# A change to a kernel

A Trainium2 kernel in raw Bass. Each change is traced through the code before it is run; then its result is given, and at the end why.

## The inputs

The reference program's inputs, by name, type and shape:

~~~text
L0_attn_x: float32 [4, 512, 128]
L0_attn_Wqa: float32 [128, 64]
L0_attn_Wqb: float32 [64, 128]
L0_attn_Wkva: float32 [128, 32]
L0_attn_Wkvb: float32 [32, 64]
L0_attn_Wout: float32 [128, 128]
L0_attn_bout: float32 [128]
L0_ffn_wi: float32 [512, 128]
L0_ffn_bi: float32 [512]
L0_ffn_wo: float32 [128, 512]
L0_ffn_bo: float32 [128]
L0_ffn_lora_A: float32 [8, 16, 128]
L0_ffn_lora_B: float32 [8, 512, 16]
L0_ffn_gate_w: float32 [8, 128]
L0_ffn_gate_b: float32 [8]
~~~

## The kernel

This version passes the check below. Parts that the changes do not touch are left out, as marked.

~~~python
from contextlib import ExitStack
import concourse.bass as bass
from concourse import mybir
ALU = mybir.AluOpType
ACT = mybir.ActivationFunctionType
AX = mybir.AxisListType
F32 = mybir.dt.float32
BF16 = mybir.dt.bfloat16
P = 128
LN_EPS = 1e-5
MASKED = -1e30
SLOTS = 8
MAX_ROW = 48
NPOS = 11
# ... lines 15 to 25 stand in the diff
def max_at(n, g, p):
    if p < MAX_UNITS - MAX_LEAD:
# ... lines 28 to 43 left out
def bass_preln_attention_moe_lora(nc: bass.Bass, x, w_q, w_kv, w_big, rows, tables, y):
    B, _, T, E = x.shape
    S = T * P
    D = 8
    H = E // D
    G = 4
    HG = H // G
    HK = H + G
    QL = w_q.shape[0]
    KVL = w_kv.shape[0]
    NE = 8
    R = P // NE
    FC = 4
    QKV = (HK + G) * D
    SCALE = float(D) ** -0.5
    assert S == 512 and E == P and HG == 4 and T == 4
    with ExitStack() as ctx:
        def sb(name, shape, dt=F32):
            return ctx.enter_context(nc.sbuf_tensor(name, shape, dt))
        def sem(name):
            return ctx.enter_context(nc.semaphore(name))
        wq_in = sb("wq_in", [QL, 2 * P])
        wkv_in = sb("wkv_in", [KVL, P + 2 * G * D])
        wbig = sb("wbig", [P, w_big.shape[1]])
        o = 0
# ... lines 69 to 76 stand in the diff
        bout_row, bo_row, gate_b_row = row_sb[:, 0:E], row_sb[:, E:2 * E], row_sb[:, 2 * E:2 * E + NE]
        tab_sb = sb("tab_sb", [P, 2 * T * D + NE])
        cos_t = tab_sb[:, 0:T * D].rearrange("p (t o d) -> p t o d", t=T, o=1)
        sin_t = tab_sb[:, T * D:2 * T * D].rearrange("p (t o d) -> p t o d", t=T, o=1)
        rank_row = tab_sb[:, 2 * T * D:2 * T * D + NE]
# ... lines 82 to 94 left out
        xn1_t = sb("xn1_t", [P, S])
# ... lines 96 to 98 left out
        rq = sb("rq", [P, T * H, D])
        rk = sb("rk", [P, T * G, D])
        rest_q = sb("rest_q", [P, T * H, D])
        rest_k = sb("rest_k", [P, T * G, D])
        q_parts = sb("q_parts", [P, T * H, SLOTS * D], BF16)
        k_parts = sb("k_parts", [P, T * G, 2, SLOTS * D], BF16)
        q_t = sb("q_t", [P, G, 2, S], BF16)
        k_t = sb("k_t", [P, G, 2, S], BF16)
        v_aug = sb("v_aug", [P, T, G, 32])
# ... lines 108 to 114 left out
        att = sb("att", [P, T, H, D])
        x_res = sb("x_res", [P, T, E])
        x_bias = sb("x_bias", [P, T, E])
        att_t = sb("att_t", [P, S])
        x1 = sb("x1", [P, T, E])
# ... lines 120 to 123 left out
        xn2 = sb("xn2", [P, T, E])
        xn2_t = sb("xn2_t", [P, S])
        logit = sb("logit", [P, T, NE])
        lmax = sb("lmax", [P, T])
# ... lines 128 to 138 stand in the diff
        hot_d = sb("hot_d", [P, T, NE])
        u = sb("u", [P, S])
        u1 = sb("u1", [P, T, NE, R])
        ud = sb("ud", [P, T, NE, R])
# ... lines 143 to 146 left out
        ffn = sb("ffn", [P, T, E])
# ... lines 148 to 150 left out
        sc_ps = ctx.enter_context(nc.psum_tensor("sc_ps", [P, 2, S], F32))
        pv_ps = ctx.enter_context(nc.psum_tensor("pv_ps", [P, S], F32))
# ... lines 153 to 158 stand in the diff
        tab_in = sem("tab_in")
        big_in = sem("big_in")
# ... lines 161 to 170 left out
        f_full = [sem("f_full0"), sem("f_full1")]
        passed = sem("passed")
        x1_done = sem("x1_done")
        logit_read = sem("logit_read")
        u_copied = sem("u_copied")
# ... lines 176 to 182 left out
        att_done = sem("att_done")
# ... lines 184 to 190 left out
        parts_done = sem("parts_done")
# ... lines 192 to 197 left out
        att_t_done = sem("att_t_done")
        stats2 = sem("stats2")
        rstd2_done = sem("rstd2_done")
        xn2_done = sem("xn2_done")
        xn2t_done = sem("xn2t_done")
# ... lines 203 to 209 left out
        ffn_done = sem("ffn_done")
        y_done = sem("y_done")
# ... lines 212 to 217 stand in the diff
        c_att = sem("c_att")
        c_ffn = sem("c_ffn")
        c_pool = sem("c_pool")
        c_pool2 = sem("c_pool2")
        HEAD_START = [(stats2, 1), (hid_done, FC), (ffn_done, 1), (y_done, 1), (y_out, 16)]
        block = ctx.enter_context(nc.Block())
        def a_jobs(first, last):
            jobs = []
            for g in range(G):
                if not (last and g >= 2):
                    jobs += [("q_t", g), ("k_t", g)]
                if g == 2 and not first:
# ... lines 230 to 232 left out
                if not (first and g == 0):
# ... lines 234 to 239 left out
        def a_index(b, name, g=0):
            if isinstance(b, int) and b < 0:
                return PRO_JOBS.index((name, g))
            if isinstance(b, int) and b == B:
                return a_index(B - 1, "out_t", 3) + 1 + LAST_JOBS.index((name, g))
            first, last = isinstance(b, int) and b == 0, isinstance(b, int) and b == B - 1
            k = a_jobs(first, last).index((name, g))
            if first:
                return len(PRO_JOBS) + k
            return (b - 1) * len(a_jobs(False, False)) + (len(PRO_JOBS) + len(a_jobs(True, False)) + k)
        def a_previous(b, name, g=0):
            if isinstance(b, int) and b < 0:
# ... lines 252 to 255 left out
            if isinstance(b, int) and b == B:
                k = LAST_JOBS.index((name, g))
                return [a_reader("out_t", 4 * B - 2), a_reader("out_t", 4 * B - 1), (ut_done, 2 * B - 1)][k]
            jobs = a_jobs(isinstance(b, int) and b == 0, isinstance(b, int) and b == B - 1)
            k = jobs.index((name, g))
            if k == 0:
                return a_reader("out_t", 4 * b - 2) if not isinstance(b, int) or b else a_reader("max_t", 0)
            before, at = jobs[k - 1]
            if before in ("u1_t", "ud_t"):
                return ut_done, 2 * b - 1 if before == "u1_t" else 2 * b
# ... lines 266 to 274 stand in the diff
            bank = f_bank(name)
            if name in F_PREP[bank]:
                ffns = 0 if isinstance(b, int) and b < 2 else b - 2
                preps, k = b, F_PREP[bank].index(name)
            else:
                ffns, k = b, F_FFN[bank].index(name)
                preps = min(b + 3, B) if isinstance(b, int) else b + 3
            return bank, len(F_FFN[bank]) * ffns + (len(F_PREP[bank]) * preps + k)
        def f_previous(b, name):
            bank = f_bank(name)
            if name in F_PREP[bank]:
                k = F_PREP[bank].index(name)
                if k > 0:
                    return [f_reader(b, F_PREP[bank][k - 1])]
                if isinstance(b, int) and b == 0:
                    return []
                if isinstance(b, int) and b == 1:
# ... lines 292 to 300 stand in the diff
            if name[0] == "c":
                if name[-1] == "+":
                    return hid_done, FC * (b + 1) + int(name[1]) + 1
# ... lines 304 to 310 stand in the diff
        def wait_apart(eng, semaphore, value):
            eng.wait_ge(semaphore, value)
            if not isinstance(value, int):
                eng.sem_inc(passed, 1)
        def rotation(t0, t1):
            both = raw[:, t0:t1, 0:HK * D].rearrange("p t (h d) -> p t h d", d=D)
            a, b, cos, sin = (v[:, t0:t1] for v in (rot_a, rot_b, cos_t, sin_t))
            n, h = t1 - t0, D // 2
            return [(a, both, cos.to_broadcast([P, n, HK, D])),
                    (b[:, :, :, 0:h], both[:, :, :, h:D], sin[:, :, :, 0:h].to_broadcast([P, n, HK, h])),
                    (b[:, :, :, h:D], both[:, :, :, 0:h], sin[:, :, :, h:D].to_broadcast([P, n, HK, h]))]
        def rotation_sums(t0, t1):
            return [(rq[:, t0 * H:t1 * H, :].rearrange("p (t h) d -> p t h d", h=H),
                     rot_a[:, t0:t1, 0:H, :], rot_b[:, t0:t1, 0:H, :]),
                    (rk[:, t0 * G:t1 * G, :].rearrange("p (t h) d -> p t h d", h=G),
                     rot_a[:, t0:t1, H:HK, :], rot_b[:, t0:t1, H:HK, :])]
        @block.sync
        def _(sp):
# ... lines 329 to 332 left out
            sp.dma_start(wbig[:, :], w_big).then_inc(big_in, 16)
            sp.dma_start(row_sb[:, :], rows.to_broadcast([P, 2 * E + NE])).then_inc(big_in, 16)
# ... lines 335 to 348 left out
            def step(b, first=False, last=False, load=True):
                for g in range(G):
# ... lines 351 to 354 left out
                    if not (last and g == 3):
                        max_rows(4 * b + g + 1, (g + 1) % G)
                    if g == 3 and not first:
# ... lines 358 to 360 left out
            step(0, first=True)
            with sp.Fori(1, B - 2) as b:
                step(b)
            step(B - 2, load=False)
            step(B - 1, last=True, load=False)
            store(B - 1)
            sp.wait_ge(y_out, 16 * (B + 1))
        @block.gpsimd
        def _(pool):
# ... lines 370 to 393 left out
            def rstd(stats, n, var, ve, out, chain, k, ready):
                wait_apart(pool, stats, n)
                nc.gpsimd.tensor_scalar(ve[:, :], var[:, :, 1], LN_EPS, None, ALU.add).then_inc(chain, 1)
                pool.wait_ge(chain, k)
# ... lines 398 to 408 stand in the diff
                for out, in0, in1 in rotation_sums(0, T):
                    last = nc.gpsimd.tensor_tensor(out, in0, in1, ALU.add)
                last.then_inc(rope_done, 1)
            def split_rests(b):
                pool.wait_ge(high_done, 2 * b + 1)
                nc.gpsimd.tensor_tensor(rest_q[:, :, :], rq[:, :, :], q_slots[:, :, 0, :], ALU.subtract)\
                  .then_inc(rest_done, 1)
                pool.wait_ge(high_done, 2 * b + 2)
                nc.gpsimd.tensor_tensor(rest_k[:, :, :], rk[:, :, :], k_slots[:, :, 0, 2, :], ALU.subtract)\
# ... lines 418 to 434 left out
            def add_out_bias(b):
# ... lines 436 to 438 left out
                nc.gpsimd.tensor_tensor(x_bias[:, :, :], x_res[:, :, :],
                                        bout_row.rearrange("p (o d) -> p o d", o=1).to_broadcast([P, T, E]),
                                        ALU.add).then_inc(bias_added, 1)
            def rstd2_of(b):
                rstd(stats2, b + 2, mv2, ve2, rstd2, c_pool2, b + 1, rstd2_done)
            def step(b, first=False, last=False):
                for g in range(G):
# ... lines 446 to 453 stand in the diff
                    if g == 0 and not first:
                        values(b, 3, 4)
                        add_out_bias(b - 1)
                    if g == 1 and not last:
                        split_rests(b + 1)
# ... lines 459 to 466 stand in the diff
            setup_others()
            pool.wait_ge(tab_in, 16)
            values(0, 0, 3)
            values(0, 3, 4)
            step(0, first=True)
            with pool.Fori(1, B - 1) as b:
                step(b)
            step(B - 1, last=True)
            add_out_bias(B - 1)
            rstd2_of(B - 1)
        @block.scalar
        def _(act):
            def a_read(b, name, g=0):
                act.wait_ge(a_full, a_index(b, name, g) + 1)
            def raw_copy(b, j):
                bank, k = f_use(b, f"qkv{j}")
                act.wait_ge(f_full[bank], k + 1)
# ... lines 484 to 486 left out
                nc.scalar.activation(raw[:, 2 * j:2 * j + 2, :],
                                     f_ps[:, bank, 0:2 * QKV].rearrange("p (t c) -> p t c", t=2), ACT.Copy)\
                  .then_inc(raw_done, 1)
            def k_t_copy(n, step, slot, g):
                a_read(step, "k_t", slot)
                wait_from(act, sc_full, EXP_UNITS * (n - 3))
                nc.scalar.activation(k_t[0:64, g, 0, :], a_bf[0:64, 0:S], ACT.Copy)
                nc.scalar.activation(k_t[64:P, g, 1, :], a_bf[64:P, 0:S], ACT.Copy).then_inc(kt_done, 1)
            def max_t_copy(n, step, slot):
                a_read(step, "max_t", slot)
                wait_from(act, max_rows_in, 32 * n)
                nc.scalar.activation(max_t[:, :, :], a_bf[0:6, :].rearrange("p (a q) -> p a q", a=2), ACT.Copy)\
# ... lines 499 to 504 left out
                  .then_inc(exp_done, 1)
            def o_copy(n):
# ... lines 507 to 512 stand in the diff
                nc.scalar.activation(out[:, :], f_ps[:, bank, :], ACT.Copy).then_inc(ready, 1)
            def a_copy(b, name, out):
                a_read(b + 1, name)
                nc.scalar.activation(out[:, :], a_ps[:, :], ACT.Copy).then_inc(ut_done, 1)
            def router_exp(b):
                act.wait_ge(logit_done, b + 1)
                nc.scalar.activation(ex[:, :, :], logit[:, :, :], ACT.Exp).then_inc(ex_done, 1)
            def relu(b, c):
                bank, k = f_use(b, f"c{c}")
                act.wait_ge(f_full[bank], k + 1)
                act.wait_ge(hid_done, FC * (b + 1))
# ... lines 524 to 535 stand in the diff
                    a_copy(b, "ud_t", ud_t)
                if (g, p) in RELU_AT:
                    relu(b, RELU_AT.index((g, p)))
            def step(b, first=False, last=False):
                for g in range(G):
                    n = 4 * b + g
# ... lines 542 to 548 stand in the diff
                        if g == 0 and p == 5 and not last:
                            f_copy(b + 1, "xn1_t", xn1_t, xn1t_done)
# ... lines 551 to 567 stand in the diff
            max_t_copy(0, -1, 0)
            act.wait_ge(big_in, 32)
            step(0, first=True)
            with act.Fori(1, B - 1) as b:
                step(b)
            step(B - 1, last=True)
            o_copy(4 * B - 1)
            for g in range(G):
                for p in range(NPOS):
                    ffn_task(B - 1, g, p)
        @block.vector
        def _(dve):
            def norm_stats(xs, st, mv, chain, k, ready):
# ... lines 581 to 586 left out
                last.then_inc(ready, 1)
            def normalise(xs, mv, rs, out, tiles, ready):
                for t in tiles:
                    last = nc.vector.tensor_scalar(out[:, t, :], xs[:, t, :], mv[:, t, 0:1], rs[:, t:t + 1],
                                                   ALU.subtract, ALU.mult)
                if t == T - 1:
                    last.then_inc(ready, 1)
# ... lines 594 to 600 left out
            def rotate_first(j):
                dve.wait_ge(raw_done, j + 1)
                dve.wait_ge(tab_in, 16)
                for out, in0, in1 in rotation(2 * j, 2 * j + 2):
                    last = nc.vector.tensor_tensor(out, in0, in1, ALU.mult)
                last.then_inc(c_rotate, 1)
                dve.wait_ge(c_rotate, j + 1)
                for out, in0, in1 in rotation_sums(2 * j, 2 * j + 2):
                    last = nc.vector.tensor_tensor(out, in0, in1, ALU.add)
                if j == 1:
                    last.then_inc(rope_done, 1)
# ... lines 612 to 625 stand in the diff
                dve.wait_ge(high_done, 2)
# ... lines 627 to 649 stand in the diff
                nc.vector.tensor_copy(q_t[:, g, :, :].rearrange("p a q -> p (a q)"), a_bf[:, :])\
                  .then_inc(qt_done, 1)
            def max_unit(n, g, k):
                t, h0, nh, width = max_place(k)
# ... lines 654 to 656 left out
                src = max_ps[:, (g + k) % 2, 0:nh * width].rearrange("p (h k) -> p h k", h=nh)
                nc.vector.tensor_reduce(neg_max[:, t, h0:h0 + nh], src, AX.X, ALU.max, negate=True)\
                  .then_inc(max_done, 1)
            def split_max(n):
# ... lines 661 to 664 left out
                nc.vector.tensor_tensor(max_rest[:, :, :], neg_max[:, :, :], max_parts[:, :, :, 0], ALU.subtract)\
# ... lines 666 to 669 left out
                nc.vector.tensor_tensor(max_parts[:, :, :, 2], max_rest[:, :, :], max_parts[:, :, :, 1], ALU.subtract)\
                  .then_inc(max_parts_done, 1)
            def normalise_att(n, b, step, slot, g):
                dve.wait_ge(a_full, a_index(step, "out_t", slot) + 1)
                v = a_ps[:, :].rearrange("p (t h d) -> p t h d", t=T, h=HG)
                nc.vector.reciprocal(rcp[:, :, :], v[:, :, :, D]).then_inc(c_att, 1)
                dve.wait_ge(c_att, n + 1)
                if g == 0:
                    wait_from(dve, att_t_done, b)
                nc.vector.tensor_tensor(att[:, :, HG * g:HG * g + HG, :], v[:, :, :, 0:D],
                                        rcp[:, :, :].rearrange("p t (h o) -> p t h o", o=1)
                                        .to_broadcast([P, T, HG, D]), ALU.mult).then_inc(att_done, 1)
            def att_t_copy(b):
                bank, k = f_use(b, "att_t")
                dve.wait_ge(f_full[bank], k + 1)
                nc.vector.tensor_copy(att_t[:, :], f_ps[:, bank, :]).then_inc(att_t_done, 1)
            def residual(b):
                bank, k = f_use(b, "x1")
                dve.wait_ge(f_full[bank], k + 1)
                dve.wait_ge(bias_added, b + 1)
                dve.wait_ge(y_done, b + 1)
                nc.vector.tensor_tensor(x1[:, :, :], f_ps[:, bank, :].rearrange("p (t d) -> p t d", t=T),
                                        x_bias[:, :, :], ALU.add).then_inc(x1_done, 1)
            def stats2_of(b):
                dve.wait_ge(x1_done, b + 1)
                norm_stats(x1, st2, mv2, c_ffn, (ROUTER_CHAIN + 1) * b + 1, stats2)
            def normalise2(b, half):
                dve.wait_ge(rstd2_done, b + 1)
# ... lines 698 to 714 stand in the diff
                linked(b, 1)
                nc.vector.tensor_tensor(logit[:, :, :], logit[:, :, :], over(lmax), ALU.subtract)\
# ... lines 717 to 750 stand in the diff
                if expert == 0:
                    linked(b, 6)
                else:
                    dve.wait_ge(hot_done, b + 1)
                out, hot = ((u1, hot1), (ud, hot_d))[expert]
                nc.vector.tensor_tensor(out[:, :, :, :], u[:, :].rearrange("p (t e r) -> p t e r", t=T, e=NE),
                                        hot[:, :, :].rearrange("p t (e o) -> p t e o", o=1)
                                        .to_broadcast([P, T, NE, R]), ALU.mult).then_inc(u_done, 1)
            def hidden(b, c):
                bank, k = f_use(b, f"c{c}+")
                dve.wait_ge(f_full[bank], k + 1)
                nc.vector.scalar_tensor_tensor(out=hid[:, c, :], in0=f_ps[:, bank, :], scalar=neg_bi[:, c:c + 1],
                                               in1=relu1[:, c, :], op0=ALU.max, op1=ALU.add).then_inc(hid_done, 1)
            def add_out_const(b):
                bank, k = f_use(b, "ffn")
                dve.wait_ge(f_full[bank], k + 1)
                nc.vector.tensor_tensor(ffn[:, :, :], f_ps[:, bank, :].rearrange("p (t d) -> p t d", t=T),
                                        out_const[:, :].rearrange("p (o d) -> p o d", o=1).to_broadcast([P, T, E]),
                                        ALU.add).then_inc(ffn_done, 1)
            def output(b):
                dve.wait_ge(ffn_done, b + 2)
                dve.wait_ge(y_out, 16 * (b + 1))
                for t in range(T):
                    last = nc.vector.scalar_tensor_tensor(out=y_sb[:, t, :], in0=ffn[:, t, :], scalar=gate[:, t:t + 1],
# ... lines 775 to 789 stand in the diff
                    task(b, *args)
                if (g, p) in HIDDEN_AT:
                    hidden(b, HIDDEN_AT.index((g, p)))
# ... lines 793 to 796 left out
            def step(b, first=False, last=False):
                for g in range(G):
                    n = 4 * b + g
                    for p in range(NPOS):
# ... lines 801 to 807 left out
                        if p == 0 and not (last and g >= 2):
                            q_t_copy(n + 2, b, g, (g + 2) % G)
                        if p == (9 if g else 5) and not (first and g == 0):
                            normalise_att(n - 1, b if g else b - 1, b, g, (g - 1) % G)
                        if not last and (g, p) in PREP_AT:
                            task, *args = PREP_AT[g, p]
# ... lines 814 to 822 stand in the diff
            nc.vector.memset(q_parts[:, :, MAX_ROW:], 0.0)
            nc.vector.memset(k_parts[:, :, :, MAX_ROW:MAX_ROW + 3], 1.0)
# ... lines 825 to 838 left out
            nc.vector.tensor_scalar(neg_bi[:, :], bi, -1.0, None, ALU.mult)
            dve.wait_ge(const_ps, 1)
            nc.vector.scalar_tensor_tensor(out=out_const[:, :], in0=bo_row, scalar=2.0, in1=max_ps[:, 1, 0:E],
                                           op0=ALU.mult, op1=ALU.add).then_inc(const_done, 1)
# ... lines 843 to 849 left out
            step(0, first=True)
            with dve.Fori(1, B - 1) as b:
                step(b)
            step(B - 1, last=True)
            normalise_att(4 * B - 1, B - 1, B, 0, 3)
            for g in range(G):
                for p in range(NPOS):
                    ffn_task(B - 1, g, p)
        @block.tensor
        def _(pe):
            def a_write(step, name, g=0):
                wait_from(pe, *a_previous(step, name, g))
            def f_write(b, name):
                for semaphore, value in f_previous(b, name):
                    pe.wait_ge(semaphore, value)
                return f_bank(name)
            def project(b, j):
                bank = f_write(b, f"qkv{j}")
                pe.wait_ge(xn1t_done, b + 1)
                for i in range(2):
                    t = 2 * j + i
                    last = nc.tensor.matmul(f_ps[:, bank, i * QKV:(i + 1) * QKV], xn1_t[:, t * P:(t + 1) * P], wqkv[:, :],
                                            start=True, stop=True)
                last.then_inc(f_full[bank], 1)
            def xn1_transpose(b):
                f_transpose(b, "xn1_t", lambda t: xn1[:, t, :], xn1_done, b + 1)
# ... lines 876 to 881 stand in the diff
                        last = nc.tensor.transpose(a_bf[:, pp * S + t * P:pp * S + (t + 1) * P],
                                                   q_parts[:, h:h + 2, :].rearrange("p h r -> p (h r)"), ident_b[:, :])
# ... lines 884 to 890 stand in the diff
                last.then_inc(a_full, 1)
            def max_unit(n, g, k):
                t, h0, nh, width = max_place(k)
# ... lines 894 to 897 left out
                bank = max_ps[:, (g + k) % 2, 0:nh * width].rearrange("p (h k) -> p h k", h=nh)
                for i in range(nh):
                    h = h0 + i
                    nc.tensor.matmul(bank[:, i, :], q_t[:, g, h // 2, t * P:(t + 1) * P], k_t[:, g, h % 2, 0:width],
                                     start=i == 0, stop=False, skip_group_check=True)
                nc.tensor.matmul(bank[:, :, width - P:width], ident_b[:, :], mask_b[:, 0:nh, :],
# ... lines 904 to 921 left out
            def weigh_values(n, b, g, k):
                j = (0, 1, 3, 2)[k]
                if k == 0:
                    wait_from(pe, o_copied, n)
                    pe.wait_ge(v_done, 2 * b + (2 if g == G - 1 else 1))
# ... lines 927 to 940 left out
            def f_transpose(b, name, src, ready, value):
                bank = f_write(b, name)
                pe.wait_ge(ready, value)
# ... lines 944 to 954 stand in the diff
                a_write(b + 1, name)
                pe.wait_ge(u_done, ready)
# ... lines 957 to 960 left out
            def base(b, c):
                bank = f_write(b, f"c{c}")
                nc.tensor.matmul(f_ps[:, bank, :], wi_t[:, c, :], xn2_t[:, :], start=True, stop=False, skip_group_check=True)
            def first_expert(b, c):
                bank = f_bank(f"c{c}")
                pe.wait_ge(ut_done, 2 * b + 1)
                nc.tensor.matmul(f_ps[:, bank, :], lb_t[:, c, :], u1_t[:, :], start=False, stop=False,
                                 skip_group_check=True).then_inc(f_full[bank], 1)
            def second_expert(b, c):
                bank = f_write(b, f"c{c}+")
                pe.wait_ge(ut_done, 2 * b + 2)
                nc.tensor.matmul(f_ps[:, bank, :], lb_t[:, c, :], ud_t[:, :], start=False, stop=True,
                                 skip_group_check=True).then_inc(f_full[bank], 1)
            def down(b, t):
                if t == 0:
                    f_write(b, "ffn")
                    pe.wait_ge(hid_done, FC * (b + 2))
                bank, _ = f_use(b, "ffn")
                for c in range(FC):
                    last = nc.tensor.matmul(f_ps[:, bank, t * P:(t + 1) * P], hid[:, c, t * P:(t + 1) * P],
                                            wo_t[:, c, :], start=c == 0, stop=c == FC - 1)
# ... lines 982 to 999 stand in the diff
                        base(b, c)
                    if (g, p) == FIRST_AT[c]:
                        first_expert(b, c)
                    if (g, p) == SECOND_AT[c]:
# ... lines 1004 to 1006 left out
            def step(b, first=False, last=False):
                for g in range(G):
                    n = 4 * b + g
                    for p in range(NPOS):
                        if p == (9 if g else 5) and not (first and g == 0):
# ... lines 1012 to 1017 left out
                        if p < T and not (first and g == 0):
                            weigh_values(n - 1, b if g else b - 1, (g - 1) % G, p)
# ... lines 1020 to 1026 stand in the diff
                        if g == 0 and not last:
                            if p == 4:
# ... lines 1029 to 1033 left out
                        if not first:
# ... lines 1035 to 1045 left out
            for c in range(FC):
                last = nc.tensor.matmul(max_ps[:, 1, 0:E], bi[:, c:c + 1].to_broadcast([P, P]), wo_t[:, c, :],
# ... lines 1048 to 1064 left out
            step(0, first=True)
            with pe.Fori(1, B - 1) as b:
                step(b)
            step(B - 1, last=True)
            for k in range(T):
                weigh_values(4 * B - 1, B - 1, G - 1, k)
            out_transpose(4 * B - 1, B, 0)
            for g in range(G):
                for p in range(NPOS):
                    ffn_task(B - 1, g, p)
def kernel(**inputs):
# ... lines 1076 to 1080 left out
    B, S, E = x.shape
    T = S // P
    G, D = 4, 8
    H = E // D
    NE, R, _ = w["L0_ffn_lora_A"].shape
    F = w["L0_ffn_wi"].shape[0]
    FC = F // P
    halves = np.array([2 * i + c for c in range(2) for i in range(D // 2)])
    q_cols = np.concatenate([h * D + halves for h in range(H)])
    k_cols = np.concatenate([(g * D + halves) * 2 for g in range(G)])
    v_cols = np.arange(G * D) * 2 + 1
# ... lines 1092 to 1097 left out
    rank = np.tile(np.arange(NE, 0, -1, dtype=np.float32), (P, 1))
# ... lines 1099 to 1121 left out
~~~

## The check

Each version is built for the chip and then run in the instruction-level simulator with its race detector on. The run must end, and the outputs must be finite and agree with the reference within bounds. A version can fail by a data race, a semaphore race, a deadlock, NaN or inf, wrong values, a read of memory that it has not written, or a refusal by the build. The simulator fills memory that was never written with NaN and refuses most reads of bytes that still belong to an earlier tile. The race detector takes semaphore waits and drains, with what follows from them, as order. Queue order serves between TensorE's matmuls and transposes, except in the row-tile case below; on another engine it does not order a compute instruction's write after an earlier compute instruction's read, whatever the distance. It also counts as data races, when nothing orders them, two engines on one PSUM bank and 32-partition quadrant, reads included; two matmuls from different row tiles of one tiling mode into one bank and quadrant; and two Pool instructions in which different Q7 cores both read or both write the same 16 partitions, the cores being counted from each operand's start partition. A wait on an engine's compute instruction covers its earlier compute instructions. Most reads of SBUF or PSUM bytes last written under another tensor's name are refused, padding included.

## Change 1, to the kernel above

~~~diff
--- before.py
+++ after.py
@@ -15,11 +15,11 @@
 MAX_UNITS = 11
 EXP_UNITS = 10
 MAX_LEAD = 6
-BASE_AT = [(1, 8), (1, 9), (2, 9), (2, 10)]
+BASE_AT = [(1, 8), (1, 7), (2, 9), (2, 10)]
 FIRST_AT = [(2, 4), (2, 5), (2, 9), (2, 10)]
 RELU_AT = [(2, 5), (2, 6), (2, 10), (3, 0)]
-SECOND_AT = [(2, 7), (2, 7), (3, 0), (3, 1)]
-HIDDEN_AT = [(2, 8), (2, 9), (3, 1), (3, 2)]
+SECOND_AT = [(2, 6), (2, 7), (3, 0), (3, 1)]
+HIDDEN_AT = [(2, 7), (2, 8), (3, 1), (3, 2)]
 DOWN_AT = [(3, 3), (3, 4), (3, 5), (3, 6)]
 SETUP_IDENT = 3
 SETUP = 9
@@ -69,8 +69,7 @@
         wi_t = wbig[:, o:o + FC * P].rearrange("p (c f) -> p c f", c=FC); o += FC * P
         lb_t = wbig[:, o:o + FC * P].rearrange("p (c f) -> p c f", c=FC); o += FC * P
         wo_t = wbig[:, o:o + FC * P].rearrange("p (c d) -> p c d", c=FC); o += FC * P
-        la_t = wbig[:, o:o + P]; o += P
-        gate_t = wbig[:, o:o + NE]; o += NE
+        la_gate_t = wbig[:, o:o + P + NE]; o += P + NE
         wout = wbig[:, o:o + P]; o += P
         bi = wbig[:, o:o + FC]; o += FC
         row_sb = sb("row_sb", [P, 2 * E + NE])
@@ -128,11 +127,10 @@
         ex = sb("ex", [P, T, NE])
         esum = sb("esum", [P, T])
         ersum = sb("ersum", [P, T])
-        top1 = sb("top1", [P, T])
-        top2 = sb("top2", [P, T])
+        best = sb("best", [P, T, NE])
         tsum = sb("tsum", [P, T])
         gate = sb("gate", [P, T])
-        tie = sb("tie", [P, T, NE])
+        tie = sb("tie", [P, T, 2, NE])
         tmax = sb("tmax", [P, T])
         hot1 = sb("hot1", [P, T, NE])
         hot2 = sb("hot2", [P, T, NE])
@@ -153,6 +151,7 @@
         a_ps = ctx.enter_context(nc.psum_tensor("a_ps", [P, S], F32))
         f_ps = ctx.enter_context(nc.psum_tensor("f_ps", [P, 2, S], F32))
         a_bf = a_ps[:, :].bitcast(BF16)
+        router_ps = f_ps[:, :, 0:2 * (P + NE)].rearrange("p k (t c) -> p k t c", t=2)
         q_slots = q_parts[:, :, :].rearrange("p r (s d) -> p r s d", d=D)
         k_slots = k_parts[:, :, :, :].rearrange("p r e (s d) -> p r e s d", d=D)
         small_in = sem("small_in")
@@ -212,6 +211,7 @@
         high_done = sem("high_done")
         rest_done = sem("rest_done")
         mid_done = sem("mid_done")
+        repeated = sem("repeated")
         c_prep = sem("c_prep")
         c_rotate = sem("c_rotate")
         c_max = sem("c_max")
@@ -266,9 +266,9 @@
             return a_reader(before, 4 * b + at + {"q_t": 2, "k_t": 2, "out_t": -1, "max_t": 1}[before])
         def a_reader(name, group):
             return {"q_t": qt_done, "k_t": kt_done, "out_t": att_done, "max_t": maxt_done}[name], group + 1
-        F_PREP = [["xn1_t", "qkv1"], ["qkv0"]]
-        F_FFN = [["x1", "xn2_t", "logit", "c0", "c0+", "c2", "c2+"],
-                 ["att_t", "u", "c1", "c1+", "c3", "c3+", "ffn"]]
+        F_PREP = [["xn1_t", "qkv0", "qkv1"], []]
+        F_FFN = [["xn2_t", "router0", "c0", "c0+", "c2", "c2+"],
+                 ["att_t", "x1", "router1", "c1", "c1+", "c3", "c3+", "ffn"]]
         def f_bank(name):
             return 0 if name in F_PREP[0] + F_FFN[0] else 1
         def f_use(b, name):
@@ -292,9 +292,11 @@
                     return [f_reader(0, F_PREP[bank][-1])]
                 return [f_reader(b - 1, F_PREP[bank][-1]), f_reader(b - 3, F_FFN[bank][-1])]
             k = F_FFN[bank].index(name)
+            if k > 0 and F_FFN[bank][k - 1][0] == "r":
+                return [(u_copied, b + 1)]
             if k > 0:
                 return [f_reader(b, F_FFN[bank][k - 1])]
-            if isinstance(b, int) and b + 2 >= B:
+            if not F_PREP[bank] or isinstance(b, int) and b + 2 >= B:
                 return [f_reader(b - 1, F_FFN[bank][-1])]
             return [f_reader(b + 2, F_PREP[bank][-1])]
         def f_reader(b, name):
@@ -304,7 +306,7 @@
                 return relu_done, FC * b + int(name[1]) + 1
             return {"xn1_t": (xn1t_done, b + 1), "qkv0": (raw_done, 2 * b + 1), "qkv1": (raw_done, 2 * b + 2),
                     "att_t": (att_t_done, b + 1), "x1": (x1_done, b + 1), "xn2_t": (xn2t_done, b + 1),
-                    "u": (u_copied, b + 1), "logit": (logit_read, b + 1), "ffn": (ffn_done, b + 2)}[name]
+                    "ffn": (ffn_done, b + 2)}[name]
         def wait_from(eng, semaphore, value):
             if not (isinstance(value, int) and value <= 0):
                 eng.wait_ge(semaphore, value)
@@ -398,11 +400,12 @@
                 nc.gpsimd.tensor_tensor(out[:, :], ve[:, :], neg_half[:, :], ALU.pow).then_inc(ready, 1)
             def rstd1_of(b):
                 rstd(stats1, b + 1, mv1, ve1, rstd1, c_pool, 2 * b if not isinstance(b, int) or b else 1, rstd1_done)
-            def rotate_products(b):
+            def rotate_products(b, k0, k1):
                 pool.wait_ge(raw_done, 2 * b + 2)
-                for out, in0, in1 in rotation(0, T):
+                for out, in0, in1 in rotation(0, T)[k0:k1]:
                     last = nc.gpsimd.tensor_tensor(out, in0, in1, ALU.mult)
-                last.then_inc(c_pool, 1)
+                if k1 == 3:
+                    last.then_inc(c_pool, 1)
             def rotate_sums(b):
                 pool.wait_ge(c_pool, 2 * b + 1)
                 pool.wait_ge(parts_done, 2 * b)
@@ -446,8 +449,6 @@
                     n = 4 * b + g
                     if g == 0 and not last:
                         rstd1_of(b + 1)
-                    if g == 1 and not first:
-                        rstd2_of(b - 1)
                     if g == 1 and not last:
                         rotate_sums(b + 1)
                     clear_later_keys(n, g, 0)
@@ -459,8 +460,12 @@
                     clear_later_keys(n, g, 1)
                     clear_later_keys(n, g, 2)
                     if g == 0 and not last:
-                        rotate_products(b + 1)
+                        rotate_products(b + 1, 0, 1)
+                    if g == 0 and not first:
+                        rstd2_of(b - 1)
                     clear_later_keys(n, g, 3)
+                    if g == 0 and not last:
+                        rotate_products(b + 1, 1, 3)
                     if g == 3 and not last:
                         values(b + 1, 0, 3)
             rstd1_of(0)
@@ -507,6 +512,19 @@
                 act.wait_ge(pv_full, n + 1)
                 wait_from(act, att_done, n)
                 nc.scalar.activation(o_sb[:, :], pv_ps[:, :], ACT.Copy).then_inc(o_copied, 1)
+            def u_copy(b):
+                act.wait_ge(logit_read, b + 1)
+                nc.scalar.activation(u[:, :].rearrange("p (k t r) -> p k t r", k=2, t=2), router_ps[:, :, :, 0:P], ACT.Copy)\
+                  .then_inc(u_copied, 1)
+            def repeat_high_q(b):
+                act.wait_ge(high_done, 2 * b + 1)
+                nc.scalar.activation(q_slots[:, :, 1:3, :], q_slots[:, :, 0:1, :].to_broadcast([P, T * H, 2, D]), ACT.Copy)
+            def repeat_mid_q(b):
+                act.wait_ge(mid_done, 2 * b + 1)
+                nc.scalar.activation(q_slots[:, :, 5, :], q_slots[:, :, 3, :], ACT.Copy).then_inc(repeated, 1)
+            def repeat_k(b):
+                act.wait_ge(parts_done, 2 * b + 2)
+                nc.scalar.activation(k_slots[:, :, 1, 0:6, :], k_slots[:, :, 0, 0:6, :], ACT.Copy).then_inc(repeated, 1)
             def f_copy(b, name, out, ready):
                 bank, k = f_use(b, name)
                 act.wait_ge(f_full[bank], k + 1)
@@ -524,12 +542,12 @@
                 nc.scalar.activation(relu1[:, c, :], f_ps[:, bank, :], ACT.Relu, bias=bi[:, c:c + 1])\
                   .then_inc(relu_done, 1)
             def ffn_task(b, g, p):
-                if (g, p) == (1, 4):
+                if (g, p) == (1, 3):
                     f_copy(b, "xn2_t", xn2_t, xn2t_done)
-                if (g, p) == (1, 7):
+                if (g, p) == (1, 6):
                     router_exp(b)
                 if (g, p) == (1, 6):
-                    f_copy(b, "u", u, u_copied)
+                    u_copy(b)
                 if (g, p) == (2, 3):
                     a_copy(b, "u1_t", u1_t)
                 if (g, p) == (2, 5):
@@ -542,7 +560,7 @@
                     for p in range(NPOS):
                         if p == (7 if g or first else 8) and not (last and g == 3):
                             max_t_copy(n + 1, b, g)
-                        if p == 2 and not (last and g >= 2):
+                        if p == (2 if g else 3) and not (last and g >= 2):
                             k_t_copy(n + 2, b, g, (g + 2) % G)
                         if p < EXP_UNITS:
                             exp_unit(n, g, p)
@@ -551,17 +569,23 @@
                         if p == 4 and not (first and g == 0):
                             o_copy(n - 1)
                         if g == 0 and not last:
-                            if p == 7:
+                            if p == 6:
                                 raw_copy(b + 1, 0)
                             if p == 8:
                                 raw_copy(b + 1, 1)
+                        if not last and (g, p) in REPEAT_AT:
+                            REPEAT_AT[g, p](b + 1)
                         if not first:
                             ffn_task(b - 1, g, p)
+            REPEAT_AT = {(1, 5): repeat_high_q, (1, 8): repeat_mid_q, (1, 10): repeat_k}
             act.wait_ge(wqkv_ps, 1)
             nc.scalar.activation(wqkv[:, :], max_ps[:, 0, 0:QKV], ACT.Copy).then_inc(wqkv_done, 1)
             f_copy(0, "xn1_t", xn1_t, xn1t_done)
             raw_copy(0, 0)
             raw_copy(0, 1)
+            repeat_high_q(0)
+            repeat_mid_q(0)
+            repeat_k(0)
             act.wait_ge(cleared, 1)
             k_t_copy(0, -1, 0, 0)
             k_t_copy(1, -1, 1, 1)
@@ -612,14 +636,11 @@
             def high_q(b):
                 dve.wait_ge(rope_done, b + 1)
                 wait_from(dve, qt_done, 4 * b)
-                nc.vector.tensor_copy(q_slots[:, :, 0:3, :], rq[:, :, :].rearrange("p r (o d) -> p r o d", o=1)
-                                      .to_broadcast([P, T * H, 3, D])).then_inc(high_done, 1)
+                nc.vector.tensor_copy(q_slots[:, :, 0, :], rq[:, :, :]).then_inc(high_done, 1)
             def high_k(b):
                 wait_from(dve, kt_done, 4 * b)
-                for e in range(2):
-                    last = nc.vector.tensor_copy(k_slots[:, :, e, 2:5, :], rk[:, :, :].rearrange("p r (o d) -> p r o d", o=1)
-                                                 .to_broadcast([P, T * G, 3, D]))
-                last.then_inc(high_done, 1)
+                nc.vector.tensor_copy(k_slots[:, :, 0, 2:5, :], rk[:, :, :].rearrange("p r (o d) -> p r o d", o=1)
+                                      .to_broadcast([P, T * G, 3, D])).then_inc(high_done, 1)
             def rests_first():
                 dve.wait_ge(high_done, 1)
                 nc.vector.tensor_tensor(rest_q[:, :, :], rq[:, :, :], q_slots[:, :, 0, :], ALU.subtract).then_inc(rest_done, 1)
@@ -627,23 +648,19 @@
                 nc.vector.tensor_tensor(rest_k[:, :, :], rk[:, :, :], k_slots[:, :, 0, 2, :], ALU.subtract).then_inc(rest_done, 1)
             def mid_q(b):
                 dve.wait_ge(rest_done, 2 * b + 1)
-                nc.vector.tensor_copy(q_slots[:, :, 3:6:2, :], rest_q[:, :, :].rearrange("p r (o d) -> p r o d", o=1)
-                                      .to_broadcast([P, T * H, 2, D])).then_inc(mid_done, 1)
+                nc.vector.tensor_copy(q_slots[:, :, 3, :], rest_q[:, :, :]).then_inc(mid_done, 1)
             def mid_k(b):
                 dve.wait_ge(rest_done, 2 * b + 2)
-                for e in range(2):
-                    last = nc.vector.tensor_copy(k_slots[:, :, e, 0:6:5, :], rest_k[:, :, :].rearrange("p r (o d) -> p r o d", o=1)
-                                                 .to_broadcast([P, T * G, 2, D]))
-                last.then_inc(mid_done, 1)
+                nc.vector.tensor_copy(k_slots[:, :, 0, 0:6:5, :], rest_k[:, :, :].rearrange("p r (o d) -> p r o d", o=1)
+                                      .to_broadcast([P, T * G, 2, D])).then_inc(mid_done, 1)
             def low_q(b):
                 dve.wait_ge(mid_done, 2 * b + 1)
                 nc.vector.tensor_tensor(q_slots[:, :, 4, :], rest_q[:, :, :], q_slots[:, :, 3, :], ALU.subtract)\
                   .then_inc(parts_done, 1)
             def low_k(b):
                 dve.wait_ge(mid_done, 2 * b + 2)
-                for e in range(2):
-                    last = nc.vector.tensor_tensor(k_slots[:, :, e, 1, :], rest_k[:, :, :], k_slots[:, :, e, 0, :], ALU.subtract)
-                last.then_inc(parts_done, 1)
+                nc.vector.tensor_tensor(k_slots[:, :, 0, 1, :], rest_k[:, :, :], k_slots[:, :, 0, 0, :], ALU.subtract)\
+                  .then_inc(parts_done, 1)
             def q_t_copy(n, step, slot, g):
                 dve.wait_ge(a_full, a_index(step, "q_t", slot) + 1)
                 wait_from(dve, sc_full, EXP_UNITS * (n - 3))
@@ -698,17 +715,19 @@
                 normalise(x1, mv2, rstd2, xn2, range(2 * half, 2 * half + 2), xn2_done)
             def over(a):
                 return a[:, :].rearrange("p (t o) -> p t o", o=1).to_broadcast([P, T, NE])
-            ROUTER_CHAIN = 13
+            ROUTER_CHAIN = 9
             def linked(b, i):
                 dve.wait_ge(c_ffn, (ROUTER_CHAIN + 1) * b + (i + 1))
             def link(ins):
                 ins.then_inc(c_ffn, 1)
-            rank = rank_row.rearrange("p (o e) -> p o e", o=1).to_broadcast([P, T, NE])
+            rank = rank_row.rearrange("p (o e) -> p o e", o=1).to_broadcast([P, 2 * T, NE])
+            tie1, tie2 = tie[:, :, 0, :], tie[:, :, 1, :]
             def router_logits(b):
-                bank, k = f_use(b, "logit")
-                dve.wait_ge(f_full[bank], k + 1)
-                nc.vector.tensor_tensor(logit[:, :, :], f_ps[:, bank, 0:T * NE].rearrange("p (t e) -> p t e", t=T),
-                                        gate_b_row.rearrange("p (o e) -> p o e", o=1).to_broadcast([P, T, NE]),
+                for name in ("router0", "router1"):
+                    bank, k = f_use(b, name)
+                    dve.wait_ge(f_full[bank], k + 1)
+                nc.vector.tensor_tensor(logit[:, :, :].rearrange("p (k t) e -> p k t e", k=2), router_ps[:, :, :, P:P + NE],
+                                        gate_b_row.rearrange("p (k t e) -> p k t e", k=1, t=1).to_broadcast([P, 2, 2, NE]),
                                         ALU.add).then_inc(logit_read, 1)
                 dve.wait_ge(logit_read, b + 1)
                 link(nc.vector.tensor_reduce(lmax[:, :], logit[:, :, :], AX.X, ALU.max))
@@ -717,34 +736,37 @@
                   .then_inc(logit_done, 1)
             def router_best(b):
                 dve.wait_ge(ex_done, b + 1)
-                link(nc.vector.tensor_reduce(top1[:, :], ex[:, :, :], AX.X, ALU.max))
                 nc.vector.tensor_reduce(esum[:, :], ex[:, :, :], AX.X, ALU.add)
+                for t in range(T):
+                    last = nc.vector.max(out=best[:, t, :], in_=ex[:, t, :])
+                link(last)
+            def router_ties(b):
                 linked(b, 2)
-                link(nc.vector.tensor_tensor(tie[:, :, :], ex[:, :, :], over(top1), ALU.is_equal))
-            def router_ties(b, i):
-                linked(b, i)
-                link(nc.vector.tensor_tensor(tie[:, :, :], tie[:, :, :], rank, ALU.mult))
-                linked(b, i + 1)
-                link(nc.vector.tensor_reduce(tmax[:, :], tie[:, :, :], AX.X, ALU.max))
+                link(nc.vector.tensor_tensor(tie[:, :, :, :],
+                                             ex[:, :, :].rearrange("p t (o e) -> p t o e", o=1).to_broadcast([P, T, 2, NE]),
+                                             best[:, :, 0:2].rearrange("p t (k o) -> p t k o", o=1)
+                                             .to_broadcast([P, T, 2, NE]), ALU.is_equal))
+                nc.vector.tensor_tensor(tsum[:, :], best[:, :, 0], best[:, :, 1], ALU.add)
+                linked(b, 3)
+                both = tie[:, :, :, :].rearrange("p t k e -> p (t k) e")
+                link(nc.vector.tensor_tensor(both, both, rank, ALU.mult))
             def router_first(b):
+                linked(b, 4)
+                link(nc.vector.tensor_reduce(tmax[:, :], tie1, AX.X, ALU.max))
+                nc.vector.reciprocal(ersum[:, :], esum[:, :])
                 linked(b, 5)
-                link(nc.vector.tensor_tensor(hot1[:, :, :], tie[:, :, :], over(tmax), ALU.is_equal))
-                nc.vector.reciprocal(ersum[:, :], esum[:, :])
+                link(nc.vector.tensor_tensor(hot1[:, :, :], tie1, over(tmax), ALU.is_equal))
             def router_others(b):
                 linked(b, 6)
-                link(nc.vector.scalar_tensor_tensor(out=ex[:, :, :], in0=hot1[:, :, :], scalar=-2.0,
-                                                    in1=ex[:, :, :], op0=ALU.mult, op1=ALU.add))
+                link(nc.vector.scalar_tensor_tensor(out=tie2, in0=hot1[:, :, :], scalar=-2.0 * NE, in1=tie2,
+                                                    op0=ALU.mult, op1=ALU.add))
+                nc.vector.tensor_tensor(gate[:, :], tsum[:, :], ersum[:, :], ALU.mult)
                 linked(b, 7)
-                link(nc.vector.tensor_reduce(top2[:, :], ex[:, :, :], AX.X, ALU.max))
-            def router_next(b):
+                link(nc.vector.tensor_reduce(tmax[:, :], tie2, AX.X, ALU.max))
+            def router_second(b):
                 linked(b, 8)
-                link(nc.vector.tensor_tensor(tie[:, :, :], ex[:, :, :], over(top2), ALU.is_equal))
-                link(nc.vector.tensor_tensor(tsum[:, :], top1[:, :], top2[:, :], ALU.add))
-            def router_second(b):
-                linked(b, 12)
-                link(nc.vector.tensor_tensor(hot2[:, :, :], tie[:, :, :], over(tmax), ALU.is_equal))
-                nc.vector.tensor_tensor(gate[:, :], tsum[:, :], ersum[:, :], ALU.mult)
-                linked(b, 13)
+                link(nc.vector.tensor_tensor(hot2[:, :, :], tie2, over(tmax), ALU.is_equal))
+                linked(b, 9)
                 nc.vector.tensor_tensor(hot_d[:, :, :], hot2[:, :, :], hot1[:, :, :], ALU.subtract).then_inc(hot_done, 1)
             def low_rank(b, expert):
                 dve.wait_ge(u_copied, b + 1)
@@ -775,15 +797,15 @@
                                                           in1=x1[:, t, :], op0=ALU.mult, op1=ALU.add)
                 last.then_inc(y_done, 1)
             def ffn_task(b, g, p):
-                if (g, p) == (0, 8):
+                if (g, p) == (0, 7):
                     att_t_copy(b)
+                if (g, p) == (0, 9):
+                    residual(b)
                 if (g, p) == (0, 10):
-                    residual(b)
-                if (g, p) == (1, 0):
                     stats2_of(b)
+                if (g, p) == (1, 1):
+                    normalise2(b, 0)
                 if (g, p) == (1, 2):
-                    normalise2(b, 0)
-                if (g, p) == (1, 3):
                     normalise2(b, 1)
                 if (g, p) in ROUTER_AT:
                     task, *args = ROUTER_AT[g, p]
@@ -814,9 +836,9 @@
                             task(b + 1, *args)
                         if not first:
                             ffn_task(b - 1, g, p)
-            ROUTER_AT = {(1, 7): [router_logits], (1, 8): [router_best], (1, 9): [router_ties, 3], (1, 10): [router_first],
-                         (2, 0): [low_rank, 0], (2, 1): [router_others], (2, 2): [router_next],
-                         (2, 3): [router_ties, 10], (2, 4): [router_second], (2, 5): [low_rank, 1]}
+            ROUTER_AT = {(1, 6): [router_logits], (1, 7): [router_best], (1, 8): [router_ties], (1, 9): [router_first],
+                         (1, 10): [low_rank, 0], (2, 0): [router_others], (2, 1): [router_second],
+                         (2, 2): [low_rank, 1]}
             PREP_AT = {(0, 2): [normalise1, 0], (0, 3): [normalise1, 1], (1, 4): [high_q], (1, 6): [high_k],
                        (1, 7): [mid_q], (1, 8): [mid_k], (1, 9): [low_q], (1, 10): [low_k]}
             stats1_of(0)
@@ -876,6 +898,7 @@
             def q_transpose(b, step, slot, g):
                 a_write(step, "q_t", slot)
                 pe.wait_ge(parts_done, 2 * b + 1)
+                pe.wait_ge(repeated, 2 * b + 1)
                 for pp in range(2):
                     for t in range(T):
                         h = t * H + HG * g + 2 * pp
@@ -884,7 +907,7 @@
                 last.then_inc(a_full, 1)
             def k_transpose(b, step, slot, g):
                 a_write(step, "k_t", slot)
-                pe.wait_ge(parts_done, 2 * b + 2)
+                pe.wait_ge(repeated, 2 * b + 2)
                 for t in range(T):
                     last = nc.tensor.transpose(a_bf[:, t * P:(t + 1) * P],
                                                k_parts[:, t * G + g, :, :].rearrange("p e r -> p (e r)"), ident_b[:, :])
@@ -944,11 +967,12 @@
                 for t in range(T):
                     last = nc.tensor.transpose(f_ps[:, bank, t * P:(t + 1) * P], src(t), ident_f[:, :])
                 last.then_inc(f_full[bank], 1)
-            def token_major(b, name, lhs, rhs, width, ready, value):
+            def token_major(b, name, lhs, rhs, tiles, ready, value):
                 bank = f_write(b, name)
                 pe.wait_ge(ready, value)
-                for t in range(T):
-                    last = nc.tensor.matmul(f_ps[:, bank, t * width:(t + 1) * width], lhs[:, t * P:(t + 1) * P], rhs,
+                width = rhs.shape[1]
+                for i, t in enumerate(tiles):
+                    last = nc.tensor.matmul(f_ps[:, bank, i * width:(i + 1) * width], lhs[:, t * P:(t + 1) * P], rhs,
                                             start=True, stop=True)
                 last.then_inc(f_full[bank], 1)
             def u_transpose(b, name, src, ready):
@@ -982,18 +1006,18 @@
                 if t == T - 1:
                     last.then_inc(f_full[bank], 1)
             def ffn_task(b, g, p):
+                if (g, p) == (0, 6):
+                    f_transpose(b, "att_t", lambda t: att[:, t, :, :].rearrange("p h d -> p (h d)"), att_done, 4 * (b + 1))
                 if (g, p) == (0, 8):
-                    f_transpose(b, "att_t", lambda t: att[:, t, :, :].rearrange("p h d -> p (h d)"), att_done, 4 * (b + 1))
-                if (g, p) == (0, 9):
-                    token_major(b, "x1", att_t, wout, P, att_t_done, b + 1)
+                    token_major(b, "x1", att_t, wout, range(T), att_t_done, b + 1)
+                if (g, p) == (1, 3):
+                    f_transpose(b, "xn2_t", lambda t: xn2[:, t, :], xn2_done, b + 1)
                 if (g, p) == (1, 4):
-                    f_transpose(b, "xn2_t", lambda t: xn2[:, t, :], xn2_done, b + 1)
-                if (g, p) == (1, 5):
-                    token_major(b, "logit", xn2_t, gate_t, NE, xn2t_done, b + 1)
-                    token_major(b, "u", xn2_t, la_t, P, xn2t_done, b + 1)
+                    token_major(b, "router0", xn2_t, la_gate_t, range(0, 2), xn2t_done, b + 1)
+                    token_major(b, "router1", xn2_t, la_gate_t, range(2, T), xn2t_done, b + 1)
                 if (g, p) == (2, 2):
                     u_transpose(b, "u1_t", u1, 2 * b + 1)
-                if (g, p) == (2, 5):
+                if (g, p) == (2, 4):
                     u_transpose(b, "ud_t", ud, 2 * b + 2)
                 for c in range(FC):
                     if (g, p) == BASE_AT[c]:
@@ -1020,7 +1044,7 @@
                         if not (last and g >= 2):
                             if p == 0:
                                 q_transpose(b + (g >= 2), b, g, (g + 2) % G)
-                            if p == 1:
+                            if p == (1 if g else 2):
                                 k_transpose(b + (g >= 2), b, g, (g + 2) % G)
                         if p == (6 if g or first else 7) and not (last and g == 3):
                             max_transpose(n + 1, b, g)
~~~

### Trace

1. The hunks in order.
- Schedule constants: `c1` base, `c0+`, hidden 0 and 1 move earlier.
- `la_t` and `gate_t` merge into `la_gate_t`, same offsets, 136 columns.
- `best` [P,T,8] is new; `tie` becomes [P,T,2,8].
- `router_ps` is a view over both `f_ps` banks, columns 0:272.
- New semaphore `repeated`.
- `F_PREP`/`F_FFN`: `qkv0` to bank 0, `x1` to bank 1, `router0/1` replace `logit`/`u`; `f_previous` and `f_reader` are adjusted.
- Pool: `rotate_products` is split; `rstd2_of` moves to g=0.
- ScalarE: new `u_copy`, `repeat_high_q`, `repeat_mid_q`, `repeat_k`; positions move.
- VectorE: the split copies write fewer slots; the router chain is rewritten with 9 links; positions move.
- TensorE: waits on `repeated`; `token_major` takes tiles; positions move.

2. Bank counters, with `f_use` = len(FFN)·ffns + len(PREP)·preps + k.
- Bank 0 has 3 prep and 6 FFN jobs. Prep 0 gives k=0..2 (prologue), prep 1 gives 3..5 (step 0), prep 2 gives 6..8 (step 1, g=0). FFN 0 starts at 3·3=9 with `xn2_t` at (1,3) of step 1, after that prep. FFN 0 takes 9..14 and prep 3 starts at 6+9=15.
- Bank 1 has 8 jobs per FFN, so k=8b+index. Increments: att_t, x1, router1, `first_expert` c1, c1+, c3, c3+, `down`, which makes 8.
- Both counters agree with the TensorE order.

3. Bank write waits.
- `qkv0` waits `xn1t_done b+1`, `qkv1` waits `raw_done 2b+1`, and `xn2_t` waits `raw_done` of prep b+2, or `c2+` of b−1 at the end.
- `att_t` waits `ffn_done b+1`, `x1` waits `att_t_done`, `router0` waits `xn2t_done`, and `router1` waits `x1_done`.
- `c0` and `c1` wait `u_copied b+1`. `u_copy` itself waits `logit_read`, so the VectorE read, the ScalarE read and the next TensorE write of both banks are chained. No bank collision is left.
- Each router matmul writes 136 fp32 columns at offset 0 or 136, inside one bank, each a single start/stop group.

4. Can the queues deadlock?
- Attention chain: PE att_t (0,6), DVE copy (0,7), PE x1 (0,8), DVE residual (0,9), stats (0,10), Pool `rstd2_of`, DVE normalise (1,1),(1,2), PE (1,3), ACT copy (1,3), PE router (1,4), DVE logits (1,6), ACT exp and `u_copy` (1,6), PE base c1 (1,7). The positions do not decrease.
- Pool now waits for stats of (0,10) before `clear_later_keys(n,0,3)`. If PE needed that clear before x1 at (0,8), a cycle would form. The body of `clear_later_keys`, its consumer and the PE positions of `project` are left out.
- (2,4) PE `ud_t` needs `u_done 2b+2` from DVE (2,2). ACT copies at (2,5), relu 0 follows at (2,5), `c0+` at (2,6), hidden 0 at (2,7). `c2` at (2,9) waits hidden 0, and `c3` at (2,10) waits hidden 1 at (2,8).
- `repeat_k` at ACT (1,10) needs `low_k` at DVE (1,10); PE consumes it at (2,1). No cycle is visible in the printed lines.

5. Pool counters. `c_pool` gets one increment from `rstd1_of` and one from `rotate_products` with `k1 == 3`, so `rotate_sums` still waits `2b+1`. `c_pool2` is separate. The three products write `rot_a` and two disjoint halves of `rot_b`, and the increment on the last covers the earlier one.

6. The repeat copies.
- `repeated` rises twice per batch, from ScalarE only. `q_transpose` waits `2b+1` from `repeat_mid_q`, which covers the earlier `repeat_high_q`. `k_transpose` waits `2b+2`, which follows `parts_done 2b+2`.
- Do ScalarE writes overtake the previous batch's transposes? `repeat_high_q` waits `high_done`, whose producer waits `qt_done 4b`. `repeat_k` follows `high_k`'s `kt_done 4b` in the same way.
- Is the next `high_q` ordered after ScalarE's read of slot 0? The chain is `qt_done`, PE transpose, `repeated`, so yes.
- Contents: q slots 0,1,2 high, 3 and 5 mid, 4 low; k half 1 is a copy of half 0, slots 0..5. These match the old layout. Slots 6 and 7 are untouched.

7. The router chain. With `ROUTER_CHAIN+1 = 10` increments per batch: stats 1, lmax 2, best 3, is_equal 4, rank product 5, tmax 6, hot1 7, stt 8, tmax 9, hot2 10. `linked(b,i)` waits `10b+i+1`, which is link i. The count agrees.
- `linked 2` covers `esum` and `best`. `tsum` is issued after link 3 and covered by link 4. `ersum` is issued after link 5 and covered by link 6, which `gate` has behind it through `linked(b, 6)`.
- `gate` is issued after link 7 and covered by link 8.
- Second write of `tmax` against its read in link 6: `linked 7` is waited first. The next batch's write against the read in link 9: `linked 9` closes it.
- `low_rank 0` waits link 6, the `hot1` writer. The stt writes only `tie2`, while `tie1` was last read in link 6.
- `ex` is no longer written by VectorE. The next exp follows `logit_done`, a later VectorE instruction, which covers the earlier reads.
- `gate` write against `output(b−1)`: `residual` waits `y_done b+1`.

8. Values.
- `best[:,:,0:2]` is taken as the largest and second largest entry. The Trainium skill describes Max8 as 8 comparators but does not state the output order; descending order is assumed, and the printed lines cannot confirm it.
- Distinct values: `tie1` and `tie2` are one-hot times rank. Adding −16·hot1 makes that position negative in `tie2`, and the maximum is the second expert's rank (at least 1).
- Equal top values: both rows hold two ranks, hot1 takes the higher one, and `tie2` keeps the other. This matches the old result.
- `logit` and `u` index t = 2k+t′, matching tiles 0,1 in bank 0 and 2,3 in bank 1.

9. The write of `u` and the read of `logit`.
- `u_copy(b)` waits `logit_read b+1`, which comes after `low_rank(b−1, 1)` on VectorE and so covers that read of `u`.
- Is the next `logit` write ordered after the exp's read? `router_best` waited `ex_done` earlier on the same engine.
- `rstd2_of(b−1)` overwrites `rstd2` after `stats2`, a VectorE increment later than the previous `normalise2`.

10. Legality. `router_logits` has one PSUM tensor input with three free dimensions. The `is_equal` operands have three free dimensions each, the stt output `tie2` has two, and all SBUF inputs start at partition 0. The ScalarE copies are bf16 in SBUF with element-aligned starts. SBUF growth is under 300 bytes per partition. One semaphore is added; the total cannot be formed because some declarations are left out.

11. Weighing. No printed line yields a fault. The open points are the omitted `clear_later_keys` and `project` positions (deadlock risk), the output order of `max`, and the builder's acceptance of the two-bank and broadcast operands. The riskiest new access is the two-bank read in `u_copy`, closed by `act.wait_ge(logit_read, b + 1)` before it and `return [(u_copied, b + 1)]` after it. The version is expected to pass.

Verdict before the run: it passes the check (chance of passing: 66 in 100).

### Result

The version passed the check.

## Why change 1 passed

A near version failed with a data race:

~~~text
PsumBankConflict: PSUM bank conflict (core 0): DVE READ(f_ps) and the earlier Activation READ(f_ps) both use PSUM bank 6, partitions 0-31, and nothing orders them: the earlier instruction is Activation instruction #102 and engine DVE is only synchronized with Activation instructions through #97.
Prior Instruction I-747 : ACT Activation wait:S[f_full1]>=R[Activation_tmp_744] out=[dt.float32@u_set:[[512, 128], [1, 512]]] in=[dt.float32@f_ps_set:[[1024, 128], [512, 2], [136, 2], [1, 128]], 0, 1, 0] func=ActivationFunctionType.Copy  update:S[u_copied]++1
[cut]
~~~

From that version to this one:

~~~diff
--- before.py
+++ after.py
@@ -294,5 +294,5 @@
             k = F_FFN[bank].index(name)
             if k > 0 and F_FFN[bank][k - 1][0] == "r":
-                return [(u_copied, b + 1), (logit_read, b + 1)]
+                return [(u_copied, b + 1)]
             if k > 0:
                 return [f_reader(b, F_FFN[bank][k - 1])]
@@ -514,7 +514,5 @@
                 nc.scalar.activation(o_sb[:, :], pv_ps[:, :], ACT.Copy).then_inc(o_copied, 1)
             def u_copy(b):
-                for name in ("router0", "router1"):
-                    bank, k = f_use(b, name)
-                    act.wait_ge(f_full[bank], k + 1)
+                act.wait_ge(logit_read, b + 1)
                 nc.scalar.activation(u[:, :].rearrange("p (k t r) -> p k t r", k=2, t=2), router_ps[:, :, :, 0:P], ACT.Copy)\
                   .then_inc(u_copied, 1)
@@ -549,5 +547,5 @@
                 if (g, p) == (1, 6):
                     router_exp(b)
-                if (g, p) == (1, 5):
+                if (g, p) == (1, 6):
                     u_copy(b)
                 if (g, p) == (2, 3):
~~~

The change merges two router products into one view, `router_ps`, which spans both banks of `f_ps` and has two readers on different engines: ScalarE takes columns `0:P` in `u_copy`, and VectorE takes `P:P + NE` in `router_logits`. The columns are disjoint, but the deciding rule goes by bank and quadrant. The check counts two engines on one bank and 32-partition quadrant as a race, reads included. The Trainium skill, "PSUM — Partial Sum Buffer", reports a measured collision error for a ScalarE read against a VectorE read, even on disjoint columns. Message and page agree.

In the near version `u_copy` waited only on `f_full`, as `router_logits` does, so both readers were released by TensorE and nothing ordered them. The message names the ScalarE side, I-747, by `update:S[u_copied]++1` and the 136-column step. The VectorE read is `router_logits`: every later VectorE read of `f_ps` follows a TensorE write that waits on `u_copied`.

Here `act.wait_ge(logit_read, b + 1)` puts the copy behind VectorE's read, which itself waited on both `f_full` counts. `return [(u_copied, b + 1)]` then holds the `c0` and `c1` writes behind both readers. The earlier kernel needed no such wait: `logit` lay in bank 0 and `u` in bank 1, one reader each. No chip run is shown.

The trace in hindsight. Step 3 decided it: it chained `logit_read`, `u_copy` and `u_copied` over both banks, and step 11 named that read as the riskiest access. No step that bears on the verdict is false; in step 10, "bf16 in SBUF" holds for the three repeat copies only, since `u_copy` reads fp32 from PSUM.

Step 4 rested on left-out lines (`clear_later_keys`, the positions of `project`), step 8 on a guess at the output order of `max`, and step 10 on an incomplete semaphore count and the builder's acceptance of the new operands. The pass settles all of these for the build and the simulator: no deadlock, operands accepted, values within bounds. It does not settle the order of `max` on the chip, nor the tie case of step 8, which the inputs may not reach.

To carry over. When a change merges two matmul outputs into one PSUM bank and two engines read different columns of it, check for a wait between the two readers, since both waiting on the producer's semaphore does not order them. Then check that the next TensorE write waits on the later reader.
